# A change to a kernel

A Trainium2 kernel in Tile for eight cores. Each change is traced through the code before it is run; then its result is given, and at the end why.

## The inputs

From the reference program:

~~~python
kernel_name = 'mk_perceiver_d1_seqx_r2_eb7e4a'
~~~

The reference program's inputs, by name, type and shape, before any split over the cores:

~~~text
x: bfloat16 [8, 64, 512]
ctx_1024: bfloat16 [8, 1601, 512]
L0_xattn_Wq: bfloat16 [512, 512]
L0_xattn_bq: bfloat16 [512]
L0_xattn_Wkv: bfloat16 [512, 1024]
L0_xattn_bkv: bfloat16 [1024]
L0_xattn_Wproj: bfloat16 [512, 512]
L0_xattn_bproj: bfloat16 [512]
L0_attn_WQ: bfloat16 [16, 512, 64]
L0_attn_WK: bfloat16 [16, 512, 64]
L0_attn_WV_down: bfloat16 [16, 512, 64]
L0_attn_WV_up: bfloat16 [16, 64, 512]
L0_ffn_Wg: bfloat16 [512, 8]
L0_ffn_bg: bfloat16 [8]
L0_ffn_W1: bfloat16 [8, 512, 2048]
L0_ffn_b1: bfloat16 [8, 2048]
L0_ffn_W2: bfloat16 [8, 2048, 512]
L0_ffn_b2: bfloat16 [8, 512]
~~~

## The kernel

This version passes the check below. Parts that the changes do not touch are left out, as marked.

~~~python
from concourse import mybir
import concourse.bass as bass
BF = mybir.dt.bfloat16
F32 = mybir.dt.float32
I32 = mybir.dt.int32
ALU = mybir.AluOpType
ACT = mybir.ActivationFunctionType
AX = mybir.AxisListType
GROUPS = [list(range(8))]
RANKS = ("core_a", "core_b", "hbm")
FMIN = -3.4028234663852886e38
LN_EXP_SET = 6
CAP = 256
DEN_LO, DEN_HI = 1e-30, 1e35
def input_shard_spec():
    return {
        "x": (RANKS, None, None),
        "ctx_1024": (RANKS, None, None),
        "L0_ffn_W1": (RANKS, None, None),
        "L0_ffn_W2": (RANKS, None, None),
        "L0_ffn_b1": (RANKS, None),
        "L0_ffn_b2": (RANKS, None),
    }
def kernel(tc, ins, outs):
    nc = tc.nc
    V, S, G, T, SP = nc.vector, nc.scalar, nc.gpsimd, nc.tensor, nc.sync
    KG = [(1536, 1, 65), (0, 4, 128), (512, 4, 128), (1024, 4, 128)]
    with (
        tc.tile_pool(name="one", bufs=1) as one,
        tc.tile_pool(name="work", bufs=2) as work,
        tc.tile_pool(name="ps_a", bufs=3, space=bass.MemoryType.PSUM) as psa,
        tc.tile_pool(name="ps_b", bufs=2, space=bass.MemoryType.PSUM) as psb,
        tc.tile_pool(name="ps_c", bufs=2, space=bass.MemoryType.PSUM) as psc,
        tc.tile_pool(name="ps_d", bufs=1, space=bass.MemoryType.PSUM) as psd,
    ):
        def sb(name, shape, dt=BF, tag=None):
            return one.tile(shape, dt, name=name, tag=tag or name)
        def wk_(name, shape, dt=BF):
            return work.tile(shape, dt, name=name, bufs=2 if name == "cT" else 1)
        def pa(shape, dt=F32):
            return psa.tile(shape, dt, name="pa")
        def pb(shape, dt=F32):
            return psb.tile(shape, dt, name="pb")
        def pc(shape, dt=F32):
            return psc.tile(shape, dt, name="pc")
        def after(a, b):
            tc.add_manual_dep(a.ins, b.ins.name, mybir.DependencyInfo(mybir.DependencyClass.NoSync, mybir.DependencyReason.DATA), reason="order")
        def row(ap):
            return ap.rearrange("(o c) -> o c", o=1)
        S.add_instruction(mybir.InstLoadActFuncSet(name=nc.get_next_instruction_name(), act_func_set_id=LN_EXP_SET, engine=mybir.EngineType.Activation, ins=[], outs=[]))
        av = psd.tile([128, 512], F32, name="av")
        line = [None]
        def kept(inst):
            if line[0] is not None:
                if line[0] is not True:
                    after(inst, line[0])
                line[0] = inst
        def mm(*args, **kw):
            kept(T.matmul(*args, **kw))
        def flp(*args):
            kept(T.transpose(*args))
        def keep_busy(n, to, rhs):
            for _ in range(n):
                mm(to[:, 0:rhs.shape[1]], wz[:], rhs, start=True, stop=True, skip_group_check=True)
        ctx = ins["ctx_1024"][0]
        Wkv = ins["L0_xattn_Wkv"].rearrange("(k p) c -> p k c", p=128)
        ctx_sb = [sb(f"ctx{g}", [kw, nt, 512]) for g, (_, nt, kw) in enumerate(KG)]
        def load_ctx(g):
            r0, nt, kw = KG[g]
            SP.dma_start(out=ctx_sb[g][:], in_=ctx[r0:r0 + nt * kw, :].rearrange("(p t) d -> p t d", t=nt))
        wk = sb("wk", [128, 4, 512])
        wv = sb("wv", [128, 4, 512])
        wq = sb("wq", [128, 4, 512])
        bqT = sb("bqT", [128, 4])
        x_sb = sb("x_sb", [64, 512])
        bpj = sb("bpj", [64, 512])
        load_ctx(0)
        load_ctx(1)
        SP.dma_start(out=x_sb[:], in_=ins["x"][0])
        for h in range(2):
            SP.dma_start(out=wk[:, :, 256 * h:256 * h + 256], in_=Wkv[:, :, 256 * h:256 * h + 256])
        SP.dma_start(out=wq[:], in_=ins["L0_xattn_Wq"].rearrange("(k p) c -> p k c", p=128))
        SP.dma_start(out=bqT[:], in_=ins["L0_xattn_bq"].rearrange("(m p) -> p m", p=128))
        SP.dma_start(out=wv[:], in_=Wkv[:, :, 512:1024])
        load_ctx(2)
        load_ctx(3)
        wp = sb("wp", [128, 4, 512])
        SP.dma_start(out=wp[:], in_=ins["L0_xattn_Wproj"].rearrange("(k p) c -> p k c", p=128))
        SP.dma_start(out=bpj[:], in_=row(ins["L0_xattn_bproj"]).to_broadcast([64, 512]))
        bvT = sb("bvT", [128, 4])
        SP.dma_start(out=bvT[:], in_=ins["L0_xattn_bkv"][512:1024].rearrange("(k p) -> p k", p=128))
        def headw(name, key):
            t = one.tile([128, 4, 16, 64], BF, name=name, tag=name)
            for k in range(4):
                SP.dma_start(out=t[:, k], in_=ins[key].rearrange("n (k p) d -> k p n d", k=4)[k])
            return t
        wU = sb("wU", [128, 8, 512])
        SP.dma_start(out=wU[:], in_=ins["L0_attn_WV_up"].rearrange("(q h) d e -> (h d) q e", h=2))
        wK = headw("wK", "L0_attn_WK")
        wQ = headw("wQ", "L0_attn_WQ")
        wD = headw("wD", "L0_attn_WV_down")
        wg = sb("wg", [128, 4, 8])
        SP.dma_start(out=wg[:], in_=ins["L0_ffn_Wg"].rearrange("(k p) e -> p k e", k=4))
        bg = sb("bg", [64, 8])
        SP.dma_start(out=bg[:], in_=row(ins["L0_ffn_bg"]).to_broadcast([64, 8]))
        w1 = sb("w1", [128, 4, 2048])
        SP.dma_start(out=w1[:], in_=ins["L0_ffn_W1"][0].rearrange("(k p) h -> p k h", k=4))
        b1 = sb("b1", [128, 16])
        SP.dma_start(out=b1[:], in_=ins["L0_ffn_b1"][0].rearrange("(p k) -> p k", k=16))
        b2 = sb("b2", [128, 512])
        G.memset(b2[:], 0.0)
        SP.dma_start(out=b2[0:1], in_=ins["L0_ffn_b2"][:, :])
        w2 = sb("w2", [128, 16, 512])
        SP.dma_start(out=w2[:], in_=ins["L0_ffn_W2"][0].rearrange("(p k) c -> p k c", k=16))
        wz = sb("wz", [128, 128])
        V.memset(wz[:], 0.0)
        ident = sb("ident", [128, 128])
        G.memset(ident[:], 0.0)
        G.affine_select(out=ident[:], in_=ident[:], compare_op=ALU.not_equal, fill=1.0, base=0, pattern=[[-1, 128]], channel_multiplier=1)
        qT = sb("qT", [128, 4, 64])
        ones1 = sb("ones1", [128, 128])
        G.memset(ones1[:], 0.0)
        G.memset(ones1[0:1], 1.0)
        eps = sb("eps", [128, 1], F32)
        G.memset(eps[:], 1e-5)
        va = []
        for g, (_, nt, kw) in enumerate(KG):
            t = sb(f"va{g}", [kw, nt, 16, 33])
            G.memset(t[:, :, :, 32:33], 1.0)
            va.append(t)
        def ln_stats(src, n, tag, behind_of):
            st = sb(tag + "_st", [n, 6], F32)
            after(V.bn_stats(out=st[:], in_=src), behind_of)
            mv = sb(tag + "_mv", [n, 2], F32)
            V.bn_aggr(out=mv[:], in_=st[:])
            return mv
        def rsqrt(out, src, bias=0.0):
            n = src.shape[0]
            S.activation(out, src, ACT.Ln, bias=eps[0:n])
            S.activation(out, out, ACT.Exp, scale=-0.5, bias=bias)
        xn1T = sb("xn1T", [128, 4, 64])
        def q_in():
            xps = pb([128, 4, 64], BF)
            for k in range(4):
                flp(xps[:, k, :], xn1[:, k * 128:(k + 1) * 128], ident[0:64, 0:64])
            V.tensor_copy(xn1T[:], xps[:])
        def q_proj():
            qps = pb([128, 4, 64])
            for m in range(4):
                for k in range(4):
                    mm(qps[:, m, :], wq[:, k, m * 128:(m + 1) * 128], xn1T[:, k, :], start=(m == 0 and k == 0), stop=(k == 3), skip_group_check=True)
            V.tensor_tensor(out=qT[:], in0=qps[:], in1=bqT[:].unsqueeze(2).to_broadcast([128, 4, 64]), op=ALU.add)
        scale = 32 ** -0.5
        kT = [sb(f"kT{g}", [128, 4, nt * kw]) for g, (_, nt, kw) in enumerate(KG)]
        marks = {}
        behind = []
        def scores(u, negmax=None):
            kw = KG[u[0][0]][2]
            n = len(u)
            pt = work.tile([128, 2, 1024], BF, name="pt", bufs=2)
            bank = [(pb, pc)[i // 2]([128, 2, 256]) for i in range(4)]
            for j, (g, t) in enumerate(u):
                for m in range(4):
                    for i in range(4):
                        hs = slice(32 * i, 32 * i + 32)
                        mm(bank[i][0:kw, j, m * 64:(m + 1) * 64], kT[g][hs, m, t * kw:(t + 1) * kw], qT[hs, m, :],
                                 start=(j == 0 and m == 0), stop=True, skip_group_check=True)
            for i in range(4):
                if negmax is not None:
                    sel, mT = negmax
                    for j in range(n):
                        for m in range(4):
                            mm(bank[i][0:kw, j, m * 64:(m + 1) * 64], sel[:, 2 * m + i // 2, 0:kw], mT[:, (i % 2) * 64:(i % 2) * 64 + 64], start=False, stop=True, skip_group_check=True)
                marks["act"] = S.activation(pt[0:kw, 0:n, i * 256:(i + 1) * 256], bank[i][0:kw, 0:n, :], ACT.Exp, scale=scale)
            return pt
        def attend(u, j, pt, first, last):
            g, t = u[j]
            kw = KG[g][2]
            for a in range(2):
                for i in range(4):
                    p = 4 * a + i
                    for h in range(2):
                        m = 2 * a + h
                        mm(av[64 * h:64 * h + 64, p * 33:p * 33 + 33], pt[0:kw, j, i * 256 + m * 64:i * 256 + m * 64 + 64], va[g][0:kw, t, 4 * m + i, :],
                           start=(first and p == 0), stop=last, skip_group_check=True)
        cTs = {}
        def flip(g, t, pool=pa, cp=V.tensor_copy):
            kw = KG[g][2]
            if g not in cTs:
                cTs[g] = wk_("cT", [128, 4, 4, 128])
            ps = pool([128, 4, 128], BF)
            for k in range(4):
                flp(ps[:, k, 0:kw], ctx_sb[g][:, t, k * 128:(k + 1) * 128], ident[0:kw, 0:kw])
            return cp(cTs[g][:, :, t, 0:kw], ps[:, :, 0:kw])
        def keys(g, between={}):
            _, nt, kw = KG[g]
            n = nt * kw
            for m in range(4):
                between.get(m, lambda: None)()
                ps = pa([128, 512])
                for k in range(4):
                    rhs = cTs[g][:, k, :, :].rearrange("p t c -> p (t c)")[:, 0:n]
                    mm(ps[:, 0:n], wk[:, k, m * 128:(m + 1) * 128], rhs, start=(k == 0), stop=(k == 3))
                (V.tensor_copy if m % 2 == 0 else S.copy)(kT[g][:, m, :], ps[:, 0:n])
        def values(g, t):
            kw = KG[g][2]
            ps = pa([128, 512])
            for k in range(4):
                mm(ps[0:kw, :], cTs[g][:, k, t, 0:kw], wv[:, k, :], start=(k == 0), stop=(k == 3))
            marks["dve"] = V.tensor_copy(va[g][:, t, :, 0:32], ps[0:kw].rearrange("p (h d) -> p h d", d=32))
        UNITS = [[(0, 0)]] + [[(g, t), (g, t + 1)] for g in (1, 2, 3) for t in (0, 2)]
        line[0] = True
        keep_busy(30, av, wz[:])
        flip(0, 0)
        for t in range(4):
            flipped = flip(1, t, (pb, pc)[t // 2], (S.copy, V.tensor_copy)[t % 2])
        mv1 = ln_stats(x_sb[:], 64, "ln1", flipped)
        r1 = sb("r1", [64, 1], F32)
        rsqrt(r1[:], mv1[:, 1:2])
        xn1 = sb("xn1", [64, 512])
        V.tensor_scalar(out=xn1[:], in0=x_sb[:], scalar1=mv1[:, 0:1], scalar2=r1[:], op0=ALU.subtract, op1=ALU.mult)
        keys(0)
        keys(1, {2: q_in, 3: q_proj})
        def unit(n, last):
            u = UNITS[n]
            pt = scores(u)
            if n > 1:
                for j in range(len(UNITS[n - 1])):
                    attend(UNITS[n - 1], j, last, False, False)
            ahead = u[0][0] in (1, 2)
            final = ahead and u[-1][1] == 3
            for j, (g, t) in enumerate(u):
                if ahead and not (final and j):
                    flip(g + 1, t)
                    if final:
                        flip(g + 1, 3)
                values(g, t)
                if n == 1 and j == 0:
                    attend(UNITS[0], 0, last, True, False)
                if final and j == 0:
                    keys(g + 1)
            behind.append(dict(marks, pe=line[0]))
            return pt
# ... lines 244 to 272 left out
        G.affine_select(out=upto[:], in_=upto[:], compare_op=ALU.is_ge, fill=0.0, base=0, pattern=[[1, 128]], channel_multiplier=-1)
# ... lines 274 to 276 left out
        own = sb("own", [128, 4, 128])
# ... lines 278 to 296 left out
        wpc, wpm = centre(wp, 4, "wp", [0, 0, 1, 1])
        wUc, wUm = centre(wU, 8, "wU", [1, 2, 2, 2, 3, 3, 4, 4], 1.0 / 16)
        xb = sb("xb", [64, 512], F32)
        G.tensor_tensor(out=xb[:], in0=x_sb[:], in1=bpj[:], op=ALU.add)
        mvb = ln_stats(xb[:], 64, "xb", behind[3]["dve"])
        V.tensor_scalar(out=xb[:], in0=xb[:], scalar1=mvb[:, 0:1], scalar2=None, op0=ALU.subtract)
# ... lines 303 to 309 left out
        for m in range(4):
            flp(xrp[:, m, :], xb[:, m * 128:(m + 1) * 128], identf[0:64, 0:64])
        xrT = sb("xrT", [128, 4, 64], F32)
        V.tensor_tensor(out=xrT[:], in0=xrp[:], in1=bws[:].unsqueeze(2).to_broadcast([128, 4, 64]), op=ALU.add)
        pt = unit(len(UNITS) - 1, pt)
        for j in range(2):
            attend(UNITS[-1], j, pt, False, j == 1)
        B4 = [128, 4, 64]
        B8 = [128, 8, 64]
        rec = sb("rec", [128, 8], F32)
        aoT = sb("aoT", [128, 2, 128])
        x1T = sb("x1T", B4, F32)
        x2T = sb("x2T", B4, F32)
        x2c = sb("x2c", [64, 512], F32)
        pay = sb("pay", [64, 273], F32)
        vd = sb("vd", B8)
        x1b = sb("x1b", B4)
        x2b = sb("x2b", B4)
        def bc(ap, n):
            return ap.unsqueeze(1).to_broadcast([ap.shape[0], n, ap.shape[1]])
        def cross_out(busy=None):
            ao = wk_("ao", [128, 8, 32])
            avv = av[:, 0:264].rearrange("p (g c) -> p g c", c=33)
            V.reciprocal(rec[:], avv[:, :, 32])
            V.tensor_tensor(out=ao[:], in0=avv[:, :, 0:32], in1=rec[:].unsqueeze(2).to_broadcast([128, 8, 32]), op=ALU.mult)
            if busy:
                busy(BUSY[0], wz[:])
            for b in range(2):
                aops = pa([128, 128], BF)
# ... lines 339 to 349 left out
        def mean_square(sq, out, cols):
            for k in range(4):
                mm(out, sq[:, k, :], cols, start=(k == 0), stop=(k == 3)) if cols.shape[1] == 1 else \
                    mm(out, cols, sq[:, k, :], start=(k == 0), stop=(k == 3))
        def headproj(w, ps, p0, p1, first=True):
            for pr in range(p0, p1):
                for k in range(4):
                    mm(ps[:, pr - p0, :], w[:, k, 2 * pr:2 * pr + 2, :].rearrange("p n d -> p (n d)"), x1b[:, k, :],
                       start=(first and pr == p0 and k == 0), stop=(k == 3), skip_group_check=True)
        def resid(r2):
            rp = wk_("rp", [128, 64], F32)
            G.tensor_scalar(out=rp[:], in0=r2[:], scalar1=1.0, scalar2=None, op0=ALU.add)
            dn = wk_("dn", B4, F32)
            G.tensor_tensor(out=dn[:], in0=x1T[:], in1=bc(rp[:], 4), op=ALU.mult)
            return dn
        def finish(dn, busy=None):
            dl = pa(B4)
            for pr in range(8):
                for m in range(4):
                    mm(dl[:, m, :], wUc[:, pr, m * 128:(m + 1) * 128], vd[:, pr, :], start=(pr == 0 and m == 0), stop=(pr == 7), skip_group_check=True)
            V.tensor_tensor(out=x2b[:], in0=dl[:], in1=dn[:], op=ALU.add)
            V.tensor_tensor(out=x2T[:], in0=dl[:], in1=dn[:], op=ALU.add)
            sq = wk_("csq", B4)
            S.activation(sq[:], x2b[:], ACT.Square)
            if busy:
                busy(BUSY[3], wz[:])
            xb = [pc([64, 2, 128], BF) for _ in range(2)]
            for m in range(4):
                flp(xb[m // 2][:, m % 2, :], x2b[:, m, :], ident[:])
            lps = pa([64, 8])
            for k in range(4):
                mm(lps[:], x2b[:, k, :], wg[:, k, :], start=(k == 0), stop=(k == 3))
            vr = pa([64, 4])
            mean_square(sq, vr[:, 0:1], mean1[:, 0:1])
            fps = pa([64, 1])
            mm(fps[:], onesb[:, 0:64], okb[:], start=True, stop=True)
            r3 = wk_("r3", [64, 1], F32)
            rsqrt(r3[:], vr[:, 0:1])
            V.tensor_copy(pay[:, 272:273], fps[:])
            payb = pay[:, 0:256].bitcast(BF)
            lg = wk_("lg", [64, 8], F32)
            V.scalar_tensor_tensor(out=lg[:], in0=lps[:], scalar=r3[:], in1=bg[:], op0=ALU.mult, op1=ALU.add)
            S.activation(payb[:, 256:512], xb[1][:].rearrange("p a b -> p (a b)"), ACT.Copy, scale=r3[:])
            V.max(out=pay[:, 256:264], in_=lg[:])
            V.tensor_scalar(out=payb[:, 0:256], in0=xb[0][:].rearrange("p a b -> p (a b)"), scalar1=r3[:], scalar2=None, op0=ALU.mult)
            done = V.max_index(out=pay[:, 264:272].bitcast(mybir.dt.uint32), in_max=pay[:, 256:264], in_values=lg[:])
            xp = pb([64, 4, 128])
            for m in range(4):
                flp(xp[:, m, :], x2T[:, m, :], identf[:])
            after(V.tensor_copy(x2c[:], xp[:].rearrange("p a b -> p (a b)")), done)
            if busy:
                busy(BUSY[5], w1[:, 0, 0:512])
        BUSY = (11, 4, 9, 10, 8, 14, 3)
        spare = pc([128, 512])
        def busy(n, rhs):
            keep_busy(n, spare, rhs)
        cross_out(busy)
        kS = sb("kS", B8)
        kq = sb("kq", B8)
# ... lines 409 to 413 left out
        H = [slice(0, 4), slice(4, 8)]
# ... lines 415 to 423 left out
        V.scalar_tensor_tensor(out=rqj[:], in0=r2[:], scalar=0.125, in1=eye[:], op0=ALU.mult, op1=ALU.mult, accum_out=rq[:])
        headproj(wQ, qps[1], 4, 8)
        for i, cp in ((0, V.tensor_copy), (1, S.copy)):
# ... lines 427 to 445 left out
        V.tensor_tensor(out=dT[:], in0=dps, in1=bc(r2[:], 8), op=ALU.mult)
# ... lines 447 to 452 left out
        d2 = pa([128, 4, 2])
        for i in range(4):
            mm(d2[:, i, :], exf[:, i * 128:(i + 1) * 128], blk[:, 63:65], start=(i == 0), stop=True, skip_group_check=True)
        rr = sb("rr", [128, 8], F32)
        V.reciprocal(rr[:], d2[:].rearrange("p a b -> p (a b)"))
        rrb = sb("rrb", [128, 8])
        V.tensor_tensor(out=rrb[:], in0=rr[:], in1=dge[:], op=ALU.mult)
        nps = pb(B8)
        spare = pb([128, 512])
        busy(BUSY[4], wz[:])
        for i in range(4):
            for h in range(2):
                mm(nps[64 * h:64 * h + 64, 2 * i:2 * i + 2, :].rearrange("p a b -> p (a b)"), rrb[:, 2 * i + h:2 * i + h + 1].to_broadcast([128, 64]), ident[:],
                   start=(i == 0), stop=True, skip_group_check=True)
        for i in range(2):
            vdi = V.tensor_tensor(out=vd[:, H[i], :], in0=nps[:, H[i], :], in1=dT[:, H[i], :], op=ALU.mult)
        junk = sb("junk", [128, 4, 64])
        zc = sb("zc", [128, 2], F32)
        for i in range(2):
            after(V.tensor_scalar(out=junk[:], in0=sT[i][:], scalar1=0.0, scalar2=0.0, op0=ALU.is_equal, op1=ALU.add, accum_out=zc[:, i:i + 1]), vdi)
        V.tensor_tensor(out=zc[:, 0:1], in0=zc[:, 0:1], in1=zc[:, 1:2], op=ALU.add)
        bad = sb("bad", [128, 3, 8], F32)
        after(V.tensor_scalar(out=bad[:, 0], in0=d2[:].rearrange("p a b -> p (a b)"), scalar1=DEN_LO, scalar2=None, op0=ALU.is_ge), vdi)
        V.scalar_tensor_tensor(out=bad[:, 0], in0=d2[:].rearrange("p a b -> p (a b)"), scalar=DEN_HI, in1=bad[:, 0], op0=ALU.is_le, op1=ALU.mult)
        after(V.tensor_scalar(out=bad[:, 1], in0=rec[:], scalar1=1.0 / DEN_HI, scalar2=None, op0=ALU.is_ge), vdi)
        V.scalar_tensor_tensor(out=bad[:, 1], in0=rec[:], scalar=1.0 / DEN_LO, in1=bad[:, 1], op0=ALU.is_le, op1=ALU.mult)
        V.tensor_scalar(out=bad[:, 2], in0=bad[:, 0], scalar1=zc[:, 0:1], scalar2=None, op0=ALU.is_gt)
        V.tensor_tensor(out=bad[:, 1], in0=bad[:, 1], in1=bad[:, 2], op=ALU.min)
        okm = sb("okm", [128, 1], F32)
        V.tensor_reduce(out=okm[:], in_=bad[:, 1], axis=AX.X, op=ALU.min)
        okb = sb("okb", [128, 1])
        V.tensor_copy(okb[:], okm[:])
        finish(dn, busy)
        ev = sb("ev", [128, 4, 273], F32)
        evb = ev[:, :, 0:256].bitcast(BF)
        m8 = ev[:, :, 256:264]
        i8 = ev[:, :, 264:266].bitcast(mybir.dt.uint32)
        s1 = sb("s1", [128, 4], F32)
        sel = sb("sel", [128, 4])
        p1 = sb("p1", [128, 4], F32)
        gate = sb("gate", [128, 4], F32)
        P = sb("P", [128, 4, CAP])
        Pg = sb("Pg", [128, 4, CAP])
        xg = sb("xg", [128, 4, CAP])
        hT = [sb(f"hT{i}", [128, 8, CAP], tag=f"ctx{i + 1}") for i in range(2)]
        x2n = sb("x2n", [128, 512])
        G.memset(x2n[64:128], 0.0)
        dl9 = sb("dl9", [128, 4, 8], F32)
        gj = sb("gj", [1, 1], F32)
        zz4 = sb("zz4", [128, 4], F32)
        gd = sb("gd", [128, 4], F32)
        def exchange():
            with tc.collective(replica_groups=GROUPS, shared_outs=[ev[:]], sems=1) as cc:
                inc = cc.remote_dma_broadcast_einops(ev[:], pay[:], remote_sem=cc.sems[0], repeat="R (t p) f -> S (R p) t f", sizes={"t": 4, "p": 16})
                cc.wait_inc(cc.sems[0], inc, acquire=[ev[:]])
        def route():
            V.tensor_scalar(out=s1[:], in0=i8[:, :, 0], scalar1=pidf[:], scalar2=None, op0=ALU.is_equal)
            marks["sel"] = V.scalar_tensor_tensor(out=sel[:], in0=i8[:, :, 1], scalar=pidf[:], in1=s1[:], op0=ALU.is_equal, op1=ALU.add)
            pos = pa([128, 4])
            mm(pos[:], upto[:], sel[:], start=True, stop=False, skip_group_check=True)
            for t in range(1, 4):
                mm(pos[:, t:4], onesb[:], sel[:, 0:4 - t], start=False, stop=(t == 3), skip_group_check=True)
            marks["p1"] = V.tensor_tensor(out=p1[:], in0=pos[:], in1=sel[:], op=ALU.mult)
        def gates():
            after(V.tensor_tensor(out=dl9[:], in0=m8, in1=m8[:, :, 0:1].to_broadcast([128, 4, 8]), op=ALU.subtract), marks["sel"])
            S.activation(dl9[:], dl9[:], ACT.Exp)
            S.activation(gj[:], dl9[0:1, 0, 0:1], ACT.Gelu)
            V.tensor_reduce(out=zz4[:], in_=dl9[:], axis=AX.X, op=ALU.add)
            e2 = dl9[:, :, 1]
            V.tensor_scalar(out=gd[:], in0=e2, scalar1=1.0, scalar2=None, op0=ALU.add)
            V.scalar_tensor_tensor(out=gd[:], in0=zz4[:], scalar=1e-12, in1=gd[:], op0=ALU.mult, op1=ALU.max)
            V.reciprocal(gd[:], gd[:])
            V.tensor_tensor(out=gate[:], in0=sel[:], in1=s1[:], op=ALU.subtract)
            V.tensor_tensor(out=gate[:], in0=gate[:], in1=e2, op=ALU.mult)
            V.tensor_tensor(out=gate[:], in0=gate[:], in1=s1[:], op=ALU.add)
            V.tensor_tensor(out=gate[:], in0=gate[:], in1=gd[:], op=ALU.mult)
        def gather(p):
            for t in range(4):
                marks["p"] = V.tensor_scalar(out=P[:, t, :], in0=iotaC[:], scalar1=p[:, t:t + 1], scalar2=None, op0=ALU.is_equal)
            if line[0] is not None:
                busy(BUSY[6], w1[:, 0, 0:512])
            xps = [pb([128, 2, CAP]) for _ in range(2)]
            for t in range(4):
                for k in range(4):
                    mm(xps[k // 2][:, k % 2, :], evb[:, t, k * 128:(k + 1) * 128], P[:, t, :],
                             start=(t == 0 and k % 2 == 0), stop=(t == 3), skip_group_check=True)
            V.tensor_copy(xg[:, 0:2, :], xps[0][:])
            S.copy(xg[:, 2:4, :], xps[1][:])
        def transposed(p, PT):
            for t in range(4):
                V.tensor_scalar(out=Pg[:, t, :], in0=iotaC[:], scalar1=p[:, t:t + 1], scalar2=gate[:, t:t + 1], op0=ALU.is_equal, op1=ALU.mult)
            for c in range(2):
                ps = pa([128, 4, 128], BF)
                for t in range(4):
                    T.transpose(ps[:, t, :], Pg[:, t, c * 128:(c + 1) * 128], ident[:])
                V.tensor_copy(PT[:, c, :, :], ps[:])
        def ffn1():
            for m in range(16):
                ps = (pb, pc)[m % 2]([128, CAP])
                for k in range(4):
                    T.matmul(ps[:], w1[:, k, m::16], xg[:, k, :], start=(k == 0), stop=(k == 3))
                S.activation(hT[m // 8][:, m % 8, :], ps[:], ACT.Gelu, bias=b1[:, m:m + 1])
        DH = [(0, 320), (320, 192)]
        def ffn2(y, dh):
            c0, n = DH[dh]
            for c in range(2):
                ps = pc([128, n])
                for m in range(16):
                    T.matmul(ps[:], hT[m // 8][:, m % 8, c * 128:(c + 1) * 128], w2[:, m, c0:c0 + n], start=(m == 0), stop=False)
                T.matmul(ps[:], ones1[:], b2[:, c0:c0 + n], start=False, stop=True)
                (V.tensor_copy if c else S.copy)(y[:, c, :], ps[:])
        def residual():
            mups = pa([64, 4])
            for i in range(4):
                T.matmul(mups[:, 0:1], aoT[:, i // 2, 64 * (i % 2):64 * (i % 2) + 64], wpm[:, i:i + 1], start=(i == 0), stop=False)
            for k in range(4):
                T.matmul(mups[:, 0:1], bvT[:, k:k + 1].to_broadcast([128, 64]), wpm[:, k:k + 1], start=False, stop=False)
            for pr in range(8):
                T.matmul(mups[:, 0:1], vd[:, pr, :], wUm[:, pr:pr + 1], start=False, stop=(pr == 7))
            mu = wk_("mu", [64, 1], F32)
            V.tensor_tensor(out=mu[:], in0=mups[:, 0:1], in1=mvb[:, 0:1], op=ALU.add)
            V.tensor_scalar(out=x2n[0:64], in0=x2c[:], scalar1=mu[:], scalar2=None, op0=ALU.add)
        def moe(name, PTs, ys):
            n_pass = len(PTs)
            for i in range(n_pass):
                p = p1
                if i:
                    p = wk_("p2", [128, 4], F32)
                    V.tensor_scalar(out=p[:], in0=p1[:], scalar1=float(-CAP * i), scalar2=None, op0=ALU.add)
                gather(p)
                line[0] = None
                ffn1()
                transposed(p, PTs[i])
                if n_pass > 1:
                    for dh in range(2):
                        ffn2(ys[i][dh], dh)
            residual()
            for dh, (c0, n) in enumerate(DH):
                if n_pass == 1:
                    ffn2(ys[0][dh], dh)
                yy = one.tile([128, 4, n], BF, name=f"yy{dh}{name}", tag=f"yy{dh}")
                z = one.tile([64, n], BF, name=f"z{dh}{name}", tag=f"z{dh}")
                fin = one.tile([64, 8, n], BF, name=f"fin{dh}{name}", tag=f"fin{dh}")
                ps = [(pb, pc)[t % 2]([128, n]) for t in range(4)]
                for i in range(n_pass):
                    for c in range(2):
                        for t in range(4):
                            T.matmul(ps[t][:], PTs[i][:, c, t, :], ys[i][dh][:, c, :], start=(i == 0 and c == 0), stop=False)
                for t in range(4):
                    T.matmul(ps[t][:], own[:, t, :], x2n[:, c0:c0 + n], start=False, stop=True)
                    (V.tensor_copy if t % 2 else S.copy)(yy[:, t, :], ps[t][:])
                with tc.collective(replica_groups=GROUPS, shared_outs=[z[:]], shared_ins=[yy[:]], sems=1) as cc:
                    inc = cc.remote_dma_broadcast_einops(z[:], yy[:], remote_sem=cc.sems[0], reduce="R (S p) t n -> S (t p) n", op=ALU.add)
                    cc.wait_inc(cc.sems[0], inc, acquire=[z[:]], acquire_for_writing=[yy[:]])
                with tc.collective(replica_groups=GROUPS, shared_outs=[fin[:]], sems=1, stream=1 if dh else None) as cc:
                    inc = cc.remote_dma_broadcast_einops(fin[:], z[:], remote_sem=cc.sems[0], repeat="R p f -> S p R f")
                    cc.wait_inc(cc.sems[0], inc, acquire=[fin[:]])
                SP.dma_start(out=outs[0][:, :, c0:c0 + n].rearrange("b p f -> p b f"), in_=fin[:])
        PT1 = sb("PT1", [128, 2, 4, 128])
        y1 = [sb(f"y1{dh}", [128, 2, n]) for dh, (_, n) in enumerate(DH)]
        exchange()
        route()
        gates()
        moe("a", [PT1], [y1])
        chk = sb("chk", [128, 36])
        i8f = sb("i8f", [128, 4, 2], F32)
        after(V.tensor_copy(i8f[:], i8), marks["p"])
        eq = [sb(f"eq{i}", [128, 4, 8]) for i in range(2)]
        for i in range(2):
            V.tensor_tensor(out=eq[i][:], in0=iota8[:].unsqueeze(1).to_broadcast([128, 4, 8]), in1=i8f[:, :, i:i + 1].to_broadcast([128, 4, 8]), op=ALU.is_equal)
        V.tensor_tensor(out=chk[:, 0:32].rearrange("p (t e) -> p t e", t=4), in0=eq[0][:], in1=eq[1][:], op=ALU.add)
        after(V.tensor_scalar(out=chk[:, 32:36], in0=ev[:, :, 272], scalar1=127.5, scalar2=10.0, op0=ALU.is_lt, op1=ALU.mult), marks["p"])
        cps = pa([1, 36])
        T.matmul(cps[:], onesb[:, 0:1], chk[:], start=True, stop=True)
        cn = sb("cn", [1, 9], F32)
        V.tensor_reduce(out=cn[:, 0:8], in_=cps[:, 0:32].rearrange("p (t e) -> p e t", t=4), axis=AX.X, op=ALU.add)
        V.tensor_reduce(out=cn[:, 8:9], in_=cps[:, 32:36], axis=AX.X, op=ALU.add)
        V.tensor_scalar(out=cn[:, 8:9], in0=cn[:, 8:9], scalar1=float(CAP), scalar2=None, op0=ALU.mult)
        cm = sb("cm", [1, 1], F32)
        V.tensor_reduce(out=cm[:], in_=cn[:], axis=AX.X, op=ALU.max)
        flag = sb("flag", [1, 1], I32)
        V.tensor_scalar(out=flag[:], in0=cm[:], scalar1=CAP + 0.5, scalar2=None, op0=ALU.is_gt)
        fv = nc.values_load(flag[0:1, 0:1], min_val=0, max_val=1)
        with tc.If(fv != 0):
# ... lines 637 to 686 left out
            zz = one.tile(B8, F32, name="zz", tag="wk")
# ... lines 688 to 691 left out
            V.tensor_tensor(out=tri[:], in0=tri[:], in1=mz[:].unsqueeze(2).to_broadcast(B8), op=ALU.subtract)
            S.activation(tri[:], tri[:], ACT.Exp, scale=0.125)
            V.tensor_reduce(out=mz[:], in_=tri[:], axis=AX.X, op=ALU.add)
            V.reciprocal(mz[:], mz[:])
            V.tensor_tensor(out=tri[:], in0=tri[:], in1=bc(eye[:], 8), op=ALU.mult)
            V.tensor_tensor(out=ex[:], in0=tri[:], in1=mz[:].unsqueeze(2).to_broadcast(B8), op=ALU.mult)
            aps = pc(B8)
            T.matmul(aps[:].rearrange("p a b -> p (a b)"), blk[:], exf, start=True, stop=True)
            V.tensor_tensor(out=vd[:], in0=aps[:], in1=dT[:], op=ALU.mult)
            finish(resid(s2))
            PT2 = sb("PT2", [128, 2, 4, 128], tag="wq")
            y2 = [sb(f"y2{dh}", [128, 2, n]) for dh, (_, n) in enumerate(DH)]
            exchange()
            route()
            gates()
            moe("b", [PT1, PT2], [y1, y2])
~~~

## The check

Each version is built for the chip and then run in the instruction-level simulator with its race detector on. The run must end, and the outputs must be finite and agree with the reference within bounds. A version can fail by a data race, a semaphore race, a deadlock, NaN or inf, wrong values, a read of memory that it has not written, or a refusal by the build. The simulator fills memory that was never written with NaN and refuses most reads of bytes that still belong to an earlier tile. Tile gives a tile its slot at its first write; tiles of one tag take their slots in the order in which the code first writes them, while other ready work may be reordered; a deadlock over slots is found when the kernel is built.

## Change 1, to the kernel above

~~~diff
--- before.py
+++ after.py
@@ -75,7 +75,8 @@
         x_sb = sb("x_sb", [64, 512])
         bpj = sb("bpj", [64, 512])
         load_ctx(0)
-        load_ctx(1)
+        for h in range(2):
+            SP.dma_start(out=ctx_sb[1][:, 2 * h:2 * h + 2, :], in_=ctx[0:512, :].rearrange("(p t) d -> p t d", t=4)[:, 2 * h:2 * h + 2, :])
         SP.dma_start(out=x_sb[:], in_=ins["x"][0])
         for h in range(2):
             SP.dma_start(out=wk[:, :, 256 * h:256 * h + 256], in_=Wkv[:, :, 256 * h:256 * h + 256])
@@ -108,8 +109,7 @@
         b1 = sb("b1", [128, 16])
         SP.dma_start(out=b1[:], in_=ins["L0_ffn_b1"][0].rearrange("(p k) -> p k", k=16))
         b2 = sb("b2", [128, 512])
-        G.memset(b2[:], 0.0)
-        SP.dma_start(out=b2[0:1], in_=ins["L0_ffn_b2"][:, :])
+        SP.dma_start(out=b2[:], in_=ins["L0_ffn_b2"][0:1, :].to_broadcast([128, 512]))
         w2 = sb("w2", [128, 16, 512])
         SP.dma_start(out=w2[:], in_=ins["L0_ffn_W2"][0].rearrange("(p k) c -> p k c", k=16))
         wz = sb("wz", [128, 128])
@@ -118,9 +118,6 @@
         G.memset(ident[:], 0.0)
         G.affine_select(out=ident[:], in_=ident[:], compare_op=ALU.not_equal, fill=1.0, base=0, pattern=[[-1, 128]], channel_multiplier=1)
         qT = sb("qT", [128, 4, 64])
-        ones1 = sb("ones1", [128, 128])
-        G.memset(ones1[:], 0.0)
-        G.memset(ones1[0:1], 1.0)
         eps = sb("eps", [128, 1], F32)
         G.memset(eps[:], 1e-5)
         va = []
@@ -183,6 +180,7 @@
                         m = 2 * a + h
                         mm(av[64 * h:64 * h + 64, p * 33:p * 33 + 33], pt[0:kw, j, i * 256 + m * 64:i * 256 + m * 64 + 64], va[g][0:kw, t, 4 * m + i, :],
                            start=(first and p == 0), stop=last, skip_group_check=True)
+        UNITS = [[(0, 0)]] + [[(g, t), (g, t + 1)] for g in (1, 2, 3) for t in (0, 2)]
         cTs = {}
         def flip(g, t, pool=pa, cp=V.tensor_copy):
             kw = KG[g][2]
@@ -192,12 +190,12 @@
             for k in range(4):
                 flp(ps[:, k, 0:kw], ctx_sb[g][:, t, k * 128:(k + 1) * 128], ident[0:kw, 0:kw])
             return cp(cTs[g][:, :, t, 0:kw], ps[:, :, 0:kw])
-        def keys(g, between={}):
+        def keys(g, between={}, pools=(pa, pa, pa, pa)):
             _, nt, kw = KG[g]
             n = nt * kw
             for m in range(4):
                 between.get(m, lambda: None)()
-                ps = pa([128, 512])
+                ps = pools[m]([128, 512])
                 for k in range(4):
                     rhs = cTs[g][:, k, :, :].rearrange("p t c -> p (t c)")[:, 0:n]
                     mm(ps[:, 0:n], wk[:, k, m * 128:(m + 1) * 128], rhs, start=(k == 0), stop=(k == 3))
@@ -205,12 +203,19 @@
         def values(g, t):
             kw = KG[g][2]
             ps = pa([128, 512])
+            if (g, t) == UNITS[-1][-1]:
+                for h, cp in enumerate((V.tensor_copy, S.copy)):
+                    if h:
+                        ps = pa([128, 256])
+                    for k in range(4):
+                        mm(ps[0:kw, 0:256], cTs[g][:, k, t, 0:kw], wv[:, k, 256 * h:256 * h + 256], start=(k == 0), stop=(k == 3))
+                    cp(va[g][:, t, 8 * h:8 * h + 8, 0:32], ps[0:kw, 0:256].rearrange("p (h d) -> p h d", d=32))
+                return
             for k in range(4):
                 mm(ps[0:kw, :], cTs[g][:, k, t, 0:kw], wv[:, k, :], start=(k == 0), stop=(k == 3))
             marks["dve"] = V.tensor_copy(va[g][:, t, :, 0:32], ps[0:kw].rearrange("p (h d) -> p h d", d=32))
-        UNITS = [[(0, 0)]] + [[(g, t), (g, t + 1)] for g in (1, 2, 3) for t in (0, 2)]
         line[0] = True
-        keep_busy(30, av, wz[:])
+        keep_busy(26, av, wz[:])
         flip(0, 0)
         for t in range(4):
             flipped = flip(1, t, (pb, pc)[t // 2], (S.copy, V.tensor_copy)[t % 2])
@@ -219,8 +224,7 @@
         rsqrt(r1[:], mv1[:, 1:2])
         xn1 = sb("xn1", [64, 512])
         V.tensor_scalar(out=xn1[:], in0=x_sb[:], scalar1=mv1[:, 0:1], scalar2=r1[:], op0=ALU.subtract, op1=ALU.mult)
-        keys(0)
-        keys(1, {2: q_in, 3: q_proj})
+        keys(1, {1: lambda: keys(0, {}, (pc, pc, pb, pb)), 2: q_in, 3: q_proj})
         def unit(n, last):
             u = UNITS[n]
             pt = scores(u)
@@ -321,7 +325,7 @@
         x1T = sb("x1T", B4, F32)
         x2T = sb("x2T", B4, F32)
         x2c = sb("x2c", [64, 512], F32)
-        pay = sb("pay", [64, 273], F32)
+        pay = sb("pay", [64, 280], F32)
         vd = sb("vd", B8)
         x1b = sb("x1b", B4)
         x2b = sb("x2b", B4)
@@ -373,33 +377,31 @@
             S.activation(sq[:], x2b[:], ACT.Square)
             if busy:
                 busy(BUSY[3], wz[:])
-            xb = [pc([64, 2, 128], BF) for _ in range(2)]
+            xb = [pc([64, w, 128], BF) for w in (1, 3)]
             for m in range(4):
-                flp(xb[m // 2][:, m % 2, :], x2b[:, m, :], ident[:])
+                flp(xb[m > 0][:, max(m - 1, 0), :], x2b[:, m, :], ident[:])
             lps = pa([64, 8])
             for k in range(4):
                 mm(lps[:], x2b[:, k, :], wg[:, k, :], start=(k == 0), stop=(k == 3))
             vr = pa([64, 4])
             mean_square(sq, vr[:, 0:1], mean1[:, 0:1])
-            fps = pa([64, 1])
+            fps = pa([64, 8])
             mm(fps[:], onesb[:, 0:64], okb[:], start=True, stop=True)
             r3 = wk_("r3", [64, 1], F32)
             rsqrt(r3[:], vr[:, 0:1])
-            V.tensor_copy(pay[:, 272:273], fps[:])
+            V.tensor_copy(pay[:, 272:280], fps[:])
             payb = pay[:, 0:256].bitcast(BF)
             lg = wk_("lg", [64, 8], F32)
             V.scalar_tensor_tensor(out=lg[:], in0=lps[:], scalar=r3[:], in1=bg[:], op0=ALU.mult, op1=ALU.add)
-            S.activation(payb[:, 256:512], xb[1][:].rearrange("p a b -> p (a b)"), ACT.Copy, scale=r3[:])
+            S.activation(payb[:, 128:512], xb[1][:].rearrange("p a b -> p (a b)"), ACT.Copy, scale=r3[:])
             V.max(out=pay[:, 256:264], in_=lg[:])
-            V.tensor_scalar(out=payb[:, 0:256], in0=xb[0][:].rearrange("p a b -> p (a b)"), scalar1=r3[:], scalar2=None, op0=ALU.mult)
+            V.tensor_scalar(out=payb[:, 0:128], in0=xb[0][:].rearrange("p a b -> p (a b)"), scalar1=r3[:], scalar2=None, op0=ALU.mult)
             done = V.max_index(out=pay[:, 264:272].bitcast(mybir.dt.uint32), in_max=pay[:, 256:264], in_values=lg[:])
             xp = pb([64, 4, 128])
             for m in range(4):
                 flp(xp[:, m, :], x2T[:, m, :], identf[:])
             after(V.tensor_copy(x2c[:], xp[:].rearrange("p a b -> p (a b)")), done)
-            if busy:
-                busy(BUSY[5], w1[:, 0, 0:512])
-        BUSY = (11, 4, 9, 10, 8, 14, 3)
+        BUSY = (9, 4, 9, 10, 8, 10, 2)
         spare = pc([128, 512])
         def busy(n, rhs):
             keep_busy(n, spare, rhs)
@@ -470,20 +472,17 @@
         zc = sb("zc", [128, 2], F32)
         for i in range(2):
             after(V.tensor_scalar(out=junk[:], in0=sT[i][:], scalar1=0.0, scalar2=0.0, op0=ALU.is_equal, op1=ALU.add, accum_out=zc[:, i:i + 1]), vdi)
-        V.tensor_tensor(out=zc[:, 0:1], in0=zc[:, 0:1], in1=zc[:, 1:2], op=ALU.add)
+        G.tensor_tensor(out=zc[:, 0:1], in0=zc[:, 0:1], in1=zc[:, 1:2], op=ALU.add)
         bad = sb("bad", [128, 3, 8], F32)
-        after(V.tensor_scalar(out=bad[:, 0], in0=d2[:].rearrange("p a b -> p (a b)"), scalar1=DEN_LO, scalar2=None, op0=ALU.is_ge), vdi)
-        V.scalar_tensor_tensor(out=bad[:, 0], in0=d2[:].rearrange("p a b -> p (a b)"), scalar=DEN_HI, in1=bad[:, 0], op0=ALU.is_le, op1=ALU.mult)
-        after(V.tensor_scalar(out=bad[:, 1], in0=rec[:], scalar1=1.0 / DEN_HI, scalar2=None, op0=ALU.is_ge), vdi)
-        V.scalar_tensor_tensor(out=bad[:, 1], in0=rec[:], scalar=1.0 / DEN_LO, in1=bad[:, 1], op0=ALU.is_le, op1=ALU.mult)
-        V.tensor_scalar(out=bad[:, 2], in0=bad[:, 0], scalar1=zc[:, 0:1], scalar2=None, op0=ALU.is_gt)
-        V.tensor_tensor(out=bad[:, 1], in0=bad[:, 1], in1=bad[:, 2], op=ALU.min)
-        okm = sb("okm", [128, 1], F32)
-        V.tensor_reduce(out=okm[:], in_=bad[:, 1], axis=AX.X, op=ALU.min)
-        okb = sb("okb", [128, 1])
-        V.tensor_copy(okb[:], okm[:])
+        for i, r in enumerate((rr, rec)):
+            G.tensor_scalar(out=bad[:, i], in0=r[:], scalar1=1.0 / DEN_HI, scalar2=None, op0=ALU.is_ge)
+            G.scalar_tensor_tensor(out=bad[:, i], in0=r[:], scalar=1.0 / DEN_LO, in1=bad[:, i], op0=ALU.is_le, op1=ALU.mult)
+        G.tensor_tensor(out=bad[:, 1], in0=bad[:, 0], in1=bad[:, 1], op=ALU.mult)
+        G.tensor_scalar(out=bad[:, 2, 0:1], in0=zc[:, 0:1], scalar1=0.0, scalar2=None, op0=ALU.is_equal)
+        okb = sb("okb", [128, 8])
+        G.tensor_scalar(out=okb[:], in0=bad[:, 1], scalar1=bad[:, 2, 0:1], scalar2=None, op0=ALU.mult)
         finish(dn, busy)
-        ev = sb("ev", [128, 4, 273], F32)
+        ev = sb("ev", [128, 4, 280], F32)
         evb = ev[:, :, 0:256].bitcast(BF)
         m8 = ev[:, :, 256:264]
         i8 = ev[:, :, 264:266].bitcast(mybir.dt.uint32)
@@ -517,12 +516,13 @@
             after(V.tensor_tensor(out=dl9[:], in0=m8, in1=m8[:, :, 0:1].to_broadcast([128, 4, 8]), op=ALU.subtract), marks["sel"])
             S.activation(dl9[:], dl9[:], ACT.Exp)
             S.activation(gj[:], dl9[0:1, 0, 0:1], ACT.Gelu)
-            V.tensor_reduce(out=zz4[:], in_=dl9[:], axis=AX.X, op=ALU.add)
+        def gates_end():
+            after(V.tensor_reduce(out=zz4[:], in_=dl9[:], axis=AX.X, op=ALU.add), marks["p"])
             e2 = dl9[:, :, 1]
             V.tensor_scalar(out=gd[:], in0=e2, scalar1=1.0, scalar2=None, op0=ALU.add)
             V.scalar_tensor_tensor(out=gd[:], in0=zz4[:], scalar=1e-12, in1=gd[:], op0=ALU.mult, op1=ALU.max)
             V.reciprocal(gd[:], gd[:])
-            V.tensor_tensor(out=gate[:], in0=sel[:], in1=s1[:], op=ALU.subtract)
+            after(V.tensor_tensor(out=gate[:], in0=sel[:], in1=s1[:], op=ALU.subtract), marks["p"])
             V.tensor_tensor(out=gate[:], in0=gate[:], in1=e2, op=ALU.mult)
             V.tensor_tensor(out=gate[:], in0=gate[:], in1=s1[:], op=ALU.add)
             V.tensor_tensor(out=gate[:], in0=gate[:], in1=gd[:], op=ALU.mult)
@@ -558,17 +558,16 @@
             for c in range(2):
                 ps = pc([128, n])
                 for m in range(16):
-                    T.matmul(ps[:], hT[m // 8][:, m % 8, c * 128:(c + 1) * 128], w2[:, m, c0:c0 + n], start=(m == 0), stop=False)
-                T.matmul(ps[:], ones1[:], b2[:, c0:c0 + n], start=False, stop=True)
-                (V.tensor_copy if c else S.copy)(y[:, c, :], ps[:])
+                    T.matmul(ps[:], hT[m // 8][:, m % 8, c * 128:(c + 1) * 128], w2[:, m, c0:c0 + n], start=(m == 0), stop=(m == 15))
+                V.tensor_tensor(out=y[:, c, :], in0=ps[:], in1=b2[:, c0:c0 + n], op=ALU.add)
         def residual():
             mups = pa([64, 4])
             for i in range(4):
-                T.matmul(mups[:, 0:1], aoT[:, i // 2, 64 * (i % 2):64 * (i % 2) + 64], wpm[:, i:i + 1], start=(i == 0), stop=False)
+                mm(mups[:, 0:1], aoT[:, i // 2, 64 * (i % 2):64 * (i % 2) + 64], wpm[:, i:i + 1], start=(i == 0), stop=False)
             for k in range(4):
-                T.matmul(mups[:, 0:1], bvT[:, k:k + 1].to_broadcast([128, 64]), wpm[:, k:k + 1], start=False, stop=False)
+                mm(mups[:, 0:1], bvT[:, k:k + 1].to_broadcast([128, 64]), wpm[:, k:k + 1], start=False, stop=False)
             for pr in range(8):
-                T.matmul(mups[:, 0:1], vd[:, pr, :], wUm[:, pr:pr + 1], start=False, stop=(pr == 7))
+                mm(mups[:, 0:1], vd[:, pr, :], wUm[:, pr:pr + 1], start=False, stop=(pr == 7))
             mu = wk_("mu", [64, 1], F32)
             V.tensor_tensor(out=mu[:], in0=mups[:, 0:1], in1=mvb[:, 0:1], op=ALU.add)
             V.tensor_scalar(out=x2n[0:64], in0=x2c[:], scalar1=mu[:], scalar2=None, op0=ALU.add)
@@ -581,29 +580,36 @@
                     V.tensor_scalar(out=p[:], in0=p1[:], scalar1=float(-CAP * i), scalar2=None, op0=ALU.add)
                 gather(p)
                 line[0] = None
+                if not i:
+                    gates_end()
                 ffn1()
                 transposed(p, PTs[i])
                 if n_pass > 1:
                     for dh in range(2):
                         ffn2(ys[i][dh], dh)
-            residual()
             for dh, (c0, n) in enumerate(DH):
                 if n_pass == 1:
                     ffn2(ys[0][dh], dh)
                 yy = one.tile([128, 4, n], BF, name=f"yy{dh}{name}", tag=f"yy{dh}")
                 z = one.tile([64, n], BF, name=f"z{dh}{name}", tag=f"z{dh}")
                 fin = one.tile([64, 8, n], BF, name=f"fin{dh}{name}", tag=f"fin{dh}")
-                ps = [(pb, pc)[t % 2]([128, n]) for t in range(4)]
+                ps = [(pb, pa)[t % 2]([128, n]) for t in range(4)]
+                if dh:
+                    for t in range(4):
+                        T.matmul(ps[t][:], own[:, t, :], x2n[:, c0:c0 + n], start=True, stop=False)
                 for i in range(n_pass):
                     for c in range(2):
                         for t in range(4):
-                            T.matmul(ps[t][:], PTs[i][:, c, t, :], ys[i][dh][:, c, :], start=(i == 0 and c == 0), stop=False)
+                            T.matmul(ps[t][:], PTs[i][:, c, t, :], ys[i][dh][:, c, :], start=(not dh and i == 0 and c == 0), stop=(i == n_pass - 1 and c == 1))
                 for t in range(4):
-                    T.matmul(ps[t][:], own[:, t, :], x2n[:, c0:c0 + n], start=False, stop=True)
                     (V.tensor_copy if t % 2 else S.copy)(yy[:, t, :], ps[t][:])
                 with tc.collective(replica_groups=GROUPS, shared_outs=[z[:]], shared_ins=[yy[:]], sems=1) as cc:
                     inc = cc.remote_dma_broadcast_einops(z[:], yy[:], remote_sem=cc.sems[0], reduce="R (S p) t n -> S (t p) n", op=ALU.add)
                     cc.wait_inc(cc.sems[0], inc, acquire=[z[:]], acquire_for_writing=[yy[:]])
+                if not dh:
+                    zr = one.tile([64, n], BF, name=f"zr{name}", tag="zr")
+                    V.tensor_tensor(out=zr[:], in0=z[:], in1=x2n[0:64, c0:c0 + n], op=ALU.add)
+                    z = zr
                 with tc.collective(replica_groups=GROUPS, shared_outs=[fin[:]], sems=1, stream=1 if dh else None) as cc:
                     inc = cc.remote_dma_broadcast_einops(fin[:], z[:], remote_sem=cc.sems[0], repeat="R p f -> S p R f")
                     cc.wait_inc(cc.sems[0], inc, acquire=[fin[:]])
@@ -611,22 +617,24 @@
         PT1 = sb("PT1", [128, 2, 4, 128])
         y1 = [sb(f"y1{dh}", [128, 2, n]) for dh, (_, n) in enumerate(DH)]
         exchange()
+        residual()
+        busy(BUSY[5], w1[:, 0, 0:512])
         route()
         gates()
         moe("a", [PT1], [y1])
-        chk = sb("chk", [128, 36])
+        chk = sb("chk", [128, 64])
         i8f = sb("i8f", [128, 4, 2], F32)
         after(V.tensor_copy(i8f[:], i8), marks["p"])
         eq = [sb(f"eq{i}", [128, 4, 8]) for i in range(2)]
         for i in range(2):
             V.tensor_tensor(out=eq[i][:], in0=iota8[:].unsqueeze(1).to_broadcast([128, 4, 8]), in1=i8f[:, :, i:i + 1].to_broadcast([128, 4, 8]), op=ALU.is_equal)
         V.tensor_tensor(out=chk[:, 0:32].rearrange("p (t e) -> p t e", t=4), in0=eq[0][:], in1=eq[1][:], op=ALU.add)
-        after(V.tensor_scalar(out=chk[:, 32:36], in0=ev[:, :, 272], scalar1=127.5, scalar2=10.0, op0=ALU.is_lt, op1=ALU.mult), marks["p"])
-        cps = pa([1, 36])
+        after(V.tensor_scalar(out=chk[:, 32:64].rearrange("p (t e) -> p t e", t=4), in0=ev[:, :, 272:280], scalar1=127.5, scalar2=10.0, op0=ALU.is_lt, op1=ALU.mult), marks["p"])
+        cps = pa([1, 64])
         T.matmul(cps[:], onesb[:, 0:1], chk[:], start=True, stop=True)
         cn = sb("cn", [1, 9], F32)
         V.tensor_reduce(out=cn[:, 0:8], in_=cps[:, 0:32].rearrange("p (t e) -> p e t", t=4), axis=AX.X, op=ALU.add)
-        V.tensor_reduce(out=cn[:, 8:9], in_=cps[:, 32:36], axis=AX.X, op=ALU.add)
+        V.tensor_reduce(out=cn[:, 8:9], in_=cps[:, 32:64], axis=AX.X, op=ALU.add)
         V.tensor_scalar(out=cn[:, 8:9], in0=cn[:, 8:9], scalar1=float(CAP), scalar2=None, op0=ALU.mult)
         cm = sb("cm", [1, 1], F32)
         V.tensor_reduce(out=cm[:], in_=cn[:], axis=AX.X, op=ALU.max)
@@ -702,6 +710,7 @@
             PT2 = sb("PT2", [128, 2, 4, 128], tag="wq")
             y2 = [sb(f"y2{dh}", [128, 2, n]) for dh, (_, n) in enumerate(DH)]
             exchange()
+            residual()
             route()
             gates()
             moe("b", [PT1, PT2], [y1, y2])
~~~

### Trace

1. The hunks, in order.
- ctx1 load: two SP DMAs into `ctx_sb[1]`, t 0:2 and 2:4.
- `b2`: a memset plus one-row DMA becomes a 128-row broadcast. `ones1` is removed.
- `UNITS` moves up. `keys` gains `pools`. `values` splits its last call. `keep_busy` goes from 30 to 26.
- `keys(0)` runs inside `keys(1)` before m=1, in banks pc, pc, pb, pb.
- `pay` and `ev` widen from 273 to 280. In `finish`, `xb` is split 1+3, `fps` is 8 wide and BUSY[5] is removed.
- Validity flags move to GpSimd. `okb` is [128,8].
- `gates` is cut in two, with `gates_end` after `gather`.
- `ffn2` adds the bias on VectorE. `residual` uses `mm` and runs after `exchange`.
- Output: ps comes from pb/pa, `own` opens the dh=1 group, and `zr` is a new tag for dh=0.
- `chk` is 64 wide. `residual()` also follows the second exchange.

2. ctx1 load. The destination is [128, 2, 512] for h=0 (t=0,1) and h=1 (t=2,3). The source is the same `(p t) d` view cut on t. Together all 4×512 elements per partition are written before `flip(1, 0..3)` reads them, and the two writes are disjoint.

3. `b2`. Is every row written? `ins["L0_ffn_b2"][0:1, :].to_broadcast([128, 512])` fills all 128 rows, in the same form as the `bpj` load. SP does no cast, and the old load of this input into the same tile was also on SP. The old product with `ones1` (row 0 ones, rest zero) added b2 row 0 to each output row. The new `V.tensor_tensor(out=y[:, c, :], in0=ps[:], in1=b2[...])` adds the same, with one PSUM input. The group now closes with `stop=(m == 15)`. No printed line still names `ones1`; the omitted lines cannot be checked.

4. Keys order. PE order with `mm` pinned is: flips, keys(1) m=0, keys(0) m=0..3, keys(1) m=1, `q_in`, m=2, `q_proj`, m=3. The pc writes at keys(0) m=0,1 need the banks of `flip(1,2)` and `flip(1,3)`, released by their copies into cT. The pb writes at m=2,3 need those of `flip(1,0)` and `flip(1,1)`, likewise copied out. `q_in` then takes the bank of keys(0) m=2, released by its V copy, and `q_proj` that of m=3, released by S. Could the PE chain wait on something behind it? Every release is a copy whose input is already complete, so no cycle arises. cT has two slots; g=2 needs the slot of g=0, whose last reader `values(0, 0)` is in unit 0, before `flip(2, 0)` in unit 1.

5. Last `values(3, 3)`. `ps` from pa serves h=0, columns 0:256 = heads 0..7; a second pa tile serves h=1, heads 8..15. Outputs are `va[g][:, t, 8*h:8*h+8, 0:32]`, and column 32 keeps its 1.0. `marks["dve"]` keeps the instruction from (3,2), which exists. `UNITS` is defined before any call.

6. `finish`. m=0 goes to xb[0][:,0]; m=1,2,3 go to xb[1][:,0..2], 3·128 = 384 columns. payb 0:128 comes from V and 128:512 from S, so 512 bf16 (256 floats) are filled. 256:264 holds the maxima, 264:272 the indices and 272:280 `fps` of width 8. All 280 columns have a writer before `exchange`. The broadcast's `f` becomes 280 on both sides.

7. Flags on GpSimd. Do any operands lie in PSUM, which the Trainium skill bars to GpSimd? `rr`, `rec`, `zc` and `bad` are SBUF tiles; the old read of `d2` is gone. The old test was LO ≤ d2 ≤ HI; the new one is 1e-35 ≤ 1/d2 ≤ 1e30, the same interval up to rounding. `bad[:,1]` becomes the product of the two. `bad[:,2,0:1]` is 1 when zc is 0, and `okb` is their product, written in all 8 columns. The matmul sums 128 ones to 128.0. `tensor_scalar` and `tensor_tensor` on GpSimd already appear in `resid`; `scalar_tensor_tensor` there is new, and the skill does not say it is refused. The V→G→PE dependencies run through tiles and get semaphores.

8. `chk`. For 32:64, `ev[:, :, 272:280]` [128,4,8] gives 10 per failing entry. `cps` is [1,64]; the second reduce takes 32 columns. With all sums at 128 it gives 0, and any failure gives at least 10·256, above CAP + 0.5. The bf16 values 0 and 10 are exact.

9. Slots around `spare`. At `finish` the name `spare` is a pb tile, beside `nps`. `xp` takes the bank of `nps` after the `vd` multiplies. `busy(BUSY[5])` after `residual()` and BUSY[6] in `gather` both write `spare`; afterwards the two `xps` tiles need `xp` (freed by the x2c copy) and `spare` (its last write is behind). `mups` in pa follows `fps`; with three slots it needs one of `lps`, `vr` and `fps` freed, and their readers depend on no later PE work. No wait points forward.

10. `residual` placement. It reads `x2c`, `vd`, `aoT`, `bvT`, `wpm`, `wUm`, `mvb`, and the printed consumers in `finish` precede it. `x2n[64:128]` is zeroed by `G.memset`. In the conditional block `finish(resid(s2))` precedes its second call, and `line[0]` is None there, so no edge reaches out of the block. Tile orders the x2n rewrite after the first pass's reads.

11. `gates_end`. `marks["p"]` is set by `gather` just before, in each pass, from the same block. `gate` is complete before its first reader `transposed`, which comes after in code. The edges go p → zz4 and p → gate; the P compares read `p1`, not `gate`, so there is no loop.

12. Output groups. dh=0: start at i=0, c=0, stop at the last i, c=1. dh=1: `own` with start=True, then all with start=False. Each ps[t] has its own bank, and `own` writes every one of its n columns on 128 partitions, so the later products add. The tiles are two pb and two pa, within 2 and 3 slots. The dh=1 tiles in pb, and the second one in pa, wait for yy copies of dh=0, which lie earlier.

13. `zr`. Does the residual belong to those rows? The reduce yields `(t p)` rows for core S; `exchange` used the same `(t p)` split of the 64 `pay` rows, and x2n[0:64] has the row order of `pay`. So z + x2n[0:64, 0:320] is the row-aligned sum, provided `own` is the selection its use implies; its contents are left out. `z` is acquired by `wait_inc` before V reads it, and the send from `zr` depends on V's write. As a send source, `zr` is an ordinary local tile just as `pay` is. Both inputs start at partition 0, so the quadrant hazard does not arise.

14. Space. Growth is about 112 + 28 + 640 + 56 bytes plus small padding, against 256 freed with `ones1`. The total cannot be formed from the printed lines.

15. Weighing. No printed line yields a fault. The riskiest new access is the `zr` add and send, closed by `acquire=[z[:]]` and the tracked write of `zr`. What remains uncertain is the builder's view of `G.scalar_tensor_tensor`, the space total and hidden uses of `ones1`. The forecast is that the version passes.

Verdict before the run: it passes the check (chance of passing: 77 in 100).

### Result

The version was refused by the build.

~~~text
ValueError: I-1360: Engine Pool is invalid for TensorScalarPtr instruction. Must be DVE. A scalar_tensor_tensor runs only on the Vector engine (DVE), and the compiler refuses the program. Use nc.vector.scalar_tensor_tensor
~~~

## Trying a fix

The message says that a `scalar_tensor_tensor` was placed on Pool, the engine behind `G`, where its instruction, `TensorScalarPtr`, must be on DVE. The only printed `G.scalar_tensor_tensor` is in the new loop over `(rr, rec)`, which issues it twice. The change moved the flag arithmetic from `V` to `G` line by line and took this form along. A repair has to supply the test r <= 1/DEN_LO and its product with the lower test. Calling the same form on `V` would do too, but would split the chain between two engines. On `G`, a `tensor_scalar` into `bad[:, 2]` and a `tensor_tensor` product compute the same, and `resid` uses both forms there. `bad[:, 2]` is free until the later `is_equal` writes its first column.

~~~diff
--- before.py
+++ after.py
@@ -477,5 +477,6 @@
         for i, r in enumerate((rr, rec)):
             G.tensor_scalar(out=bad[:, i], in0=r[:], scalar1=1.0 / DEN_HI, scalar2=None, op0=ALU.is_ge)
-            G.scalar_tensor_tensor(out=bad[:, i], in0=r[:], scalar=1.0 / DEN_LO, in1=bad[:, i], op0=ALU.is_le, op1=ALU.mult)
+            G.tensor_scalar(out=bad[:, 2], in0=r[:], scalar1=1.0 / DEN_LO, scalar2=None, op0=ALU.is_le)
+            G.tensor_tensor(out=bad[:, i], in0=bad[:, i], in1=bad[:, 2], op=ALU.mult)
         G.tensor_tensor(out=bad[:, 1], in0=bad[:, 0], in1=bad[:, 1], op=ALU.mult)
         G.tensor_scalar(out=bad[:, 2, 0:1], in0=zc[:, 0:1], scalar1=0.0, scalar2=None, op0=ALU.is_equal)
~~~

No printed `scalar_tensor_tensor` is left on `G`. The scratch column block adds no tile and no bytes, and its reuse across i = 0, i = 1 and the final `is_equal` is ordered through the tile. The products of 0 and 1 are exact. Faults that the refusal could have hidden are the pointer scalar of the `okb` line on `G`, the SBUF total and the left-out lines. The version probably passes. Chance of passing: 81 in 100.

The patched version passed the check.

The pass confirms that the fused form on `G` was what the build refused, and that the `okb` pointer scalar and the space total pass too; the patched version was not run on a chip. The patch cures the fault and keeps the flags on `G`, at the price of one more instruction per loop pass. "Line by line" is not exact: the change also replaced `d2` by `rr` and dropped the `min` reduction.

## Why change 1 failed

The rule that decides comes from the build: a `scalar_tensor_tensor` runs only on the Vector engine. Memory placement does not enter, since `rr`, `rec` and `bad` are all in SBUF. Before the change, the same range test stood as `V.scalar_tensor_tensor(out=bad[:, 1], in0=rec[:], ...)`, on the engine that the build demands.

On a chip. The build refuses this version, so no program exists and nothing reaches a chip.

The trace in hindsight. Step 7 went wrong. It stopped on the right instruction, called it new on GpSimd, and let it through for want of a rule against it. The uses of `tensor_scalar` and `tensor_tensor` in `resid` that it cited are of other instructions.

The printed code gave a warning. Every other `scalar_tensor_tensor` printed is issued on `V` (those that write `lg`, `rqj`, `sel`, `gd` and the two old `bad` rows), and `resid` uses only the two simpler forms on `G`. This shows a pattern without proving the rule; the build's message supplies it.

Step 15 listed "the builder's view of `G.scalar_tensor_tensor`" as uncertain, yet forecast a pass at 77. Its sentence "No printed line yields a fault" is false: the refused line is printed in the diff. The interval of step 7, 1e-35 to 1e30, holds; the patched version keeps it and passed.

To carry over. When a change moves an instruction to another engine, check that exact instruction on that engine; legality of `tensor_scalar` and `tensor_tensor` on Pool says nothing of the fused `scalar_tensor_tensor`, which the build accepts only on the Vector engine.
